# A change to a kernel

A Trainium2 kernel in raw Bass. Each change is traced through the code before it is run; then its result is given, and at the end why.

## The inputs

The reference program's inputs, by name, type and shape:

~~~text
L0_attn_x: float32 [32, 256, 128]
L0_attn_Wkqv: float32 [16, 128, 264]
L0_attn_bkqv: float32 [16, 264]
L0_attn_Wp: float32 [128, 128]
L0_attn_bp: float32 [128]
L0_ffn_gate_w: float32 [16, 128]
L0_ffn_e_bias: float32 [16]
L0_ffn_gate_proj: float32 [16, 64, 128]
L0_ffn_up_proj: float32 [16, 64, 128]
L0_ffn_down_proj: float32 [16, 128, 64]
L0_ffn_shared_gate_w: float32 [64, 128]
L0_ffn_shared_up_w: float32 [64, 128]
L0_ffn_shared_down_w: float32 [128, 64]
L1_attn_wq: float32 [128, 128]
L1_attn_wk: float32 [128, 128]
L1_attn_wv: float32 [128, 128]
L1_attn_wo: float32 [128, 128]
L1_ffn_w1: float32 [128, 512]
L1_ffn_b1: float32 [512]
L1_ffn_w2: float32 [512, 128]
L1_ffn_b2: float32 [128]
~~~

## The kernel

This version passes the check below. Parts that the changes do not touch are left out, as marked.

~~~python
from contextlib import ExitStack
import concourse.bass as bass
from concourse import mybir
ALU = mybir.AluOpType
ACT = mybir.ActivationFunctionType
F32 = mybir.dt.float32
BF16 = mybir.dt.bfloat16
F32R = mybir.dt.float32r
AX_X = mybir.AxisListType.X
P = 128
H = 16
DH = P // H
N = 256
TB = N // P
VW = DH + 1
LN_EPS = 1e-5
E = 16
# ... lines 18 to 26 left out
TC = CHUNK // P
WIDTH = 512
WB = WIDTH // P
# ... lines 30 to 33 left out
R_BP, R_EB, R_B2, R_WIDTH = 0, P, P + E, 2 * P + E
# ... lines 35 to 46 left out
    def sb(self, name, shape, dt=F32):
        return self.stack.enter_context(self.nc.sbuf_tensor(name, shape, dt))
# ... lines 49 to 52 left out
def load_and_fold(nc, io, keep, tiles):
    with ExitStack() as stack:
# ... lines 55 to 60 left out
        ones_row = m.sb("ones_row", [1, P])
# ... lines 62 to 77 left out
        x_in = [m.sem(f"x_in{half}") for half in range(2)]
# ... lines 79 to 107 left out
        job(DVE_COPY, P, R_WIDTH, [(slice(0, R_WIDTH), ones_row[:, :], bias_row[:, :])], keep.biases[:, :])
# ... lines 109 to 124 left out
        with nc.Block() as block:
            @block.sync
            def _(sp):
# ... lines 128 to 132 left out
                for dst, src in (
# ... lines 134 to 138 left out
                    (bias_row[:, R_B2:R_B2 + P], row("L1_ffn_b2")),
# ... lines 140 to 165 left out
            def _(pool):
                nc.gpsimd.memset(eps[:, :], LN_EPS).then_inc(eps_set, 1)
                nc.gpsimd.memset(ones_row[:, :], 1.0).then_inc(ones_set, 1)
                for g in range(H // 4):
                    flat = lambda part: part[:, 4 * g:4 * g + 4, :].rearrange("p a b -> p (a b)")
                    pool.wait_ge(read_by_act, by_act(turned + g))
                    nc.gpsimd.tensor_scalar(flat(keep.fold_hi), exact[:, g % 2, :], 1.0, 0.0, ALU.mult, ALU.add
# ... lines 173 to 177 left out
            def _(pe):
                pe.wait_ge(ident_in, 16)
                pe.wait_ge(consts_in, 16)
                for n, (kind, parts, cols, items, dst) in enumerate(jobs):
# ... lines 182 to 205 left out
                    for at, (c, lhsT, rhs) in enumerate(items):
                        if rhs is None:
# ... lines 208 to 303 left out
def causal_attention(nc, keep, batches):
    pairs = batches // 2
    PT = 2 * TB
# ... lines 307 to 315 left out
    with ExitStack() as stack:
# ... lines 317 to 407 left out
        def pe_values(pe, p, u, i):
# ... lines 409 to 416 left out
            for q in range(GH):
                nc.tensor.matmul(o_ps[q * ROWS:(q + 1) * ROWS, a * N:(a + 1) * N], v[:, i, a * TB, g * GH + q, :],
                                 pT[:, u % 2, q, 0:2, :], start=True, stop=False, skip_group_check=True)
            for q in range(GH):
                last = nc.tensor.matmul(o_ps[q * ROWS:(q + 1) * ROWS, a * N + P:(a + 1) * N],
                                        v[:, i, a * TB + 1, g * GH + q, :], pT[:, u % 2, q, 2, :], start=False,
                                        stop=True, skip_group_check=True)
# ... lines 424 to 471 left out
        def pool_round(hi, exact):
            nc.gpsimd.tensor_tensor(hi[:, 0:4], exact[:, 0:4], ones[:, :], ALU.mult)
            return nc.gpsimd.tensor_scalar(hi[:, 4:W2], exact[:, 4:W2], 1.0, 0.0, ALU.mult, ALU.add)
# ... lines 475 to 481 left out
        def pool_add_bias(pool, p):
            pool.wait_ge(xh_done, (p + 1) * PT)
            xs = keep.x[:, bass.ds(p * PT, PT), :]
            nc.gpsimd.tensor_tensor(xs, xs, keep.biases[:, R_BP:R_BP + P].unsqueeze(1).to_broadcast([P, PT, P]),
                                    ALU.add).then_inc(bp_added, 1)
# ... lines 487 to 501 left out
        def dve_max(dve, p, s):
# ... lines 503 to 508 left out
            for q in range(heads):
                scores = s_ps[kind][:, q * width:(q + 1) * width]
                last = nc.vector.tensor_tensor_reduce(out=scores, in0=scores, in1=keep.mask[:, N - width:N], scale=-1.0,
                                                      scalar=3.4e38, op0=ALU.add, op1=ALU.min,
# ... lines 513 to 528 left out
        def dve_normalise(dve, p, t):
# ... lines 530 to 534 left out
            nc.vector.tensor_tensor(attn[:, t, :].rearrange("p (h e) -> p h e", h=H), by_head[:, :, 0:DH],
                                    rec[:, t, :].unsqueeze(2).to_broadcast([P, H, DH]), ALU.mult
                                    ).then_inc(attn_done, 1)
        def dve_residual(dve, p):
            dve.wait_ge(proj_ready, p + 1)
            dve.wait_ge(bp_added, p + 1)
            xs = keep.x[:, bass.ds(p * PT, PT), :]
            nc.vector.tensor_tensor(xs, misc[:, :].rearrange("p (t d) -> p t d", t=PT), xs, ALU.add
# ... lines 543 to 562 left out
        END = pairs - 1
# ... lines 564 to 710 left out
def moe(nc, keep, tiles):
# ... lines 712 to 729 left out
    with ExitStack() as stack:
# ... lines 731 to 805 left out
        def pe_down(pe, n):
# ... lines 807 to 812 left out
            for t in range(TC):
                last = nc.tensor.matmul(y_ps[:, t * P:(t + 1) * P], inter[0:rows, q, t * P:(t + 1) * P],
                                        keep.downT[0:rows, j, :], start=(j == 0 and t == 0),
                                        stop=(j == BLOCKS - 1), skip_group_check=True)
# ... lines 817 to 853 left out
        def dve_route(dve, r, part):
# ... lines 855 to 860 left out
            def group_ranks(d):
# ... lines 862 to 864 left out
                then(v.tensor_tensor(grank[:, :, hi], grank[:, :, hi], gtest[:, :, lo], ALU.add))
# ... lines 866 to 868 left out
            if part == 0:
# ... lines 870 to 873 left out
                bias = keep.biases[:, R_EB:R_EB + E].unsqueeze(1).to_broadcast([P, T2, E])
                then(v.tensor_tensor(choice[:, :, :], score[:, :, :], bias, ALU.add))
                half = choice[:, :, :].rearrange("p t (q a) -> p (t q) a", a=2)
                hi2f = hi2[:, :, :, :].rearrange("p t g h -> p (t g h)")
                sum2f = sum2[:, :, :, :].rearrange("p t g h -> p (t g h)")
                v.tensor_tensor(hi2f, half[:, :, 0], half[:, :, 1], ALU.max)
                then(v.tensor_tensor(sum2f, half[:, :, 0], half[:, :, 1], ALU.add))
                hi2p = hi2[:, :, :, :].rearrange("p t g h -> p (t g) h")
                sum2p = sum2[:, :, :, :].rearrange("p t g h -> p (t g) h")
                v.tensor_tensor(gs, hi2p[:, :, 0], hi2p[:, :, 1], ALU.add)
                then(v.tensor_tensor(gt, sum2p[:, :, 0], sum2p[:, :, 1], ALU.max))
                then(v.tensor_tensor(gs, gs, gt, ALU.max))
                then(v.tensor_copy(grank[:, :, :], level[:, :].unsqueeze(1).to_broadcast([P, T2, NG])))
            elif part < NG:
                group_ranks(part)
            elif part == 4:
                then(v.tensor_scalar(gtest[:, :, :], grank[:, :, :], float(TOPK_GROUP), None, ALU.is_lt))
                grouped = choice[:, :, :].rearrange("p t (g a) -> p (t g) a", g=NG)
                then(v.tensor_tensor(grouped, grouped, gt.unsqueeze(2).to_broadcast([P, T2 * NG, EG]), ALU.mult))
# ... lines 893 to 895 left out
            elif part == 5:
                fourth = top[:, :, TOP_K - 1:TOP_K].to_broadcast([P, T2, E])
                v.tensor_tensor(above[:, :, :], choice[:, :, :], fourth, ALU.is_gt)
                then(v.tensor_tensor(tied[:, :, :], choice[:, :, :], fourth, ALU.is_equal))
            elif part == 6:
                v.tensor_reduce(total[:, :], above[:, :, :], AX_X, ALU.add)
                then(v.tensor_tensor_scan(out=nth[:, :], data0=run[:, :], data1=tied[:, :, :].rearrange("p t e -> p (t e)"),
                                          initial=0.0, op0=ALU.mult, op1=ALU.add))
                then(v.tensor_tensor(nths, nths, total[:, :].unsqueeze(2).to_broadcast([P, T2, E]), ALU.add))
                then(v.scalar_tensor_tensor(out=tied[:, :, :], in0=nths, scalar=float(TOP_K),
                                            in1=tied[:, :, :], op0=ALU.is_le, op1=ALU.mult))
            elif part == 7:
                then(v.tensor_tensor(above[:, :, :], above[:, :, :], tied[:, :, :], ALU.add))
                then(v.tensor_tensor(test[:, :, :], above[:, :, :], score[:, :, :], ALU.mult))
                then(v.tensor_reduce(total[:, :], test[:, :, :], AX_X, ALU.add))
            else:
                then(v.tensor_scalar(total[:, :], total[:, :], 1e-20, None, ALU.add))
                then(v.reciprocal(inv[:, :], total[:, :]))
                after(dve, w_turned, r)
                for i in range(2):
                    at = slice(i * TC, (i + 1) * TC)
                    last = v.scalar_tensor_tensor(out=weight[:, :, i, :], in0=test[:, at, :], scalar=SCALING,
                                                  in1=inv[:, at].unsqueeze(2).to_broadcast([P, TC, E]),
# ... lines 919 to 921 left out
        def dve_ahead(dve):
            for t in range(TC):
                n = TC + t
                nc.vector.tensor_scalar(xh[:, 1, t, :], keep.x[:, n, :], keep.rstd_col(n), keep.shift_col(n),
                                        ALU.mult, ALU.add).then_inc(ahead_done, 1)
            dve.wait_ge(xh_turned, 2)
            nc.vector.tensor_copy(xTs[:, 1, :], y_ps[:, :]).then_inc(ahead_done, 1)
        def dve_residual(dve, c):
            dve.wait_ge(down_done, (c + 1) * BLOCKS)
            xs = keep.x[:, c * TC:(c + 1) * TC, :]
            nc.vector.tensor_tensor(xs, y_ps[:, :].rearrange("p (t d) -> p t d", t=TC), xs, ALU.add).then_inc(res_done, 1)
# ... lines 933 to 940 left out
        with nc.Block() as block:
# ... lines 942 to 1040 left out
            def _(dve):
# ... lines 1042 to 1045 left out
                for n in range(LAST):
# ... lines 1047 to 1055 left out
                            dve.wait_ge(w_in[c % 2][j // PIECE], 32 * (c // 2 + 1))
                        dve.wait_ge(gated_done, product + 1)
                        after(dve, down_done, n - RING + 1)
                        nc.vector.tensor_tensor(inter[:, q, :], gated[:, j % 2, :], w_all[:, c % 2, j, :],
                                                ALU.mult).then_inc(inter_done, 1)
                    else:
                        dve.wait_ge(down_done, n - RING + 1)
                        nc.vector.tensor_tensor(inter[0:INTER, q, :], g_ps[q][INTER:P, :], act_g[INTER:P, q, :],
                                                ALU.mult).then_inc(inter_done, 1)
                    if j == 0 and c > 0:
                        dve_residual(dve, c - 1)
                    if j == 3 and c > 0:
                        dve_stats(dve, c - 1)
                    if j == 4 and c > 0:
                        dve_aggregate(dve, c - 1)
                    for of_pair, part in route_at.get(n, ()):
                        dve_route(dve, of_pair, part)
                dve_residual(dve, chunks - 1)
                dve_stats(dve, chunks - 1)
                dve_aggregate(dve, chunks - 1)
def hyperbolic_attention_and_mlp(nc, io, keep, y_dram, batches):
    GROUP = 4
    GROUPS = H // GROUP
    HP = H // 2
    PITCH = 64
    DROWS = 3 * DH + 4
    IROW, IROWS = 32, 6
    NORM_Q, NORM_K = 3 * DH, 3 * DH + 2
    W2 = 2 * N
# ... lines 1085 to 1096 stand in the diff
    with ExitStack() as stack:
        m = Names(nc, stack)
        xh = m.sb("xh3", [P, TB, P])
        xTs = m.sb("xTs3", [P, 2, N])
        sq = m.sb("sq", [P, TB, 2 * P])
        sides = m.sb("sides", [P, TB, 2, H])
        signs = m.sb("signs", [P, 2, TB, 2, H])
        rows = m.sb("rows", [P, 2, TB, H, PITCH], F32R)
        rowsT = m.sb("rowsT", [P, RING, 2, N], F32R)
        u = m.sb("u", [P, RING, 2 * W2])
        spare = m.sb("spare", [P, HP, 2 * W2])
        v = m.sb("v3", [P, TURN, TB, H, ROWS])
        o = m.sb("o3", [P, TURN, GROUPS, N])
        rec = m.sb("rec3", [P, TB, H])
        attn = m.sb("attn3", [P, TB, P])
        attnT = m.sb("attnT3", [P, N])
        part_stats = m.sb("part_stats3", [P, TURN, TB, 6])
        part_mv = m.sb("part_mv3", [P, TURN, TB, 2])
        eps = m.sb("eps4", [P, 1])
        std4 = m.sb("std4", [P, TURN, TB])
        rstd4 = m.sb("rstd4", [P, TURN, TB])
        xh4 = m.sb("xh4", [P, TURN, TB, P])
        hidden = m.sb("hidden", [P, WB, N])
        w1_rows = m.sb("w1_rows", [P, WIDTH])
        w1 = m.sb("w1", [P, WIDTH])
        w2 = m.sb("w2", [P, WB, P])
# ... lines 1123 to 1129 stand in the diff
        r_ps = [m.ps(f"r_ps{n}", [P, 512]) for n in range(2)]
        misc = m.ps("misc3", [P, 512])
        spread = lambda at, n, form, **by: r_ps[1][:, at:at + n].rearrange(form, **by)
        norm2 = spread(0, 64, "p (j s h) -> p j s h", s=2, h=H)
        gap = spread(64, 64, "p (j s h) -> p j s h", s=2, h=H)
        whole = spread(128, 64, "p (j s h) -> p j s h", s=2, h=H)
        inverse = spread(256, 128, "p (a j s h) -> p a j s h", a=2, s=2, h=H)
        far = spread(384, 64, "p (a j h) -> p a j h", a=2, h=H)
        S_ = m.sem
        zeroed, v_cleared, stats_done = S_("zeroed"), S_("v_cleared"), S_("stats_done3")
        var_done = S_("var_done3")
        xh_done, xh_turned, xT_done, qkv_ready = S_("xh_done3"), S_("xh_turned3"), S_("xT_done3"), S_("qkv_ready")
        hi_done, qkv_taken = S_("hi_done"), S_("qkv_taken")
        norm2_done, gap_done = S_("norm2_done"), S_("gap_done")
        sides_done, inverse_done, masked_done, far_done = S_("sides_done"), S_("inverse_done"), S_("masked_done"), S_("far_done")
        inv_hi_done, rows_done, rows_turned, rowsT_done = S_("inv_hi_done"), S_("rows_done"), S_("rows_turned"), [S_(f"rowsT_done{n}") for n in range(2)]
        pair_ready, dist_done, u_done = S_("pair_ready"), S_("dist_done"), S_("u_done")
        raised = S_("raised")
        prod_done, root_done, ln_done, w_done, pv_done = S_("prod_done"), S_("root_done"), S_("ln_done"), S_("w_done"), S_("pv_done3")
        sum_landed = [S_(f"sum_landed{n}") for n in range(HP // 2)]
        o_copied, o_turned, rec_done, attn_done = S_("o_copied3"), S_("o_turned3"), S_("rec_done3"), S_("attn_done3")
        attn_turned, attnT_done, proj_ready, res_done = S_("attn_turned3"), S_("attnT_done3"), S_("proj_ready3"), S_("res_done3")
# ... lines 1152 to 1157 stand in the diff
        def slot(i, p):
            return (i * HP + p) % RING
        def next_pair(b, p, one_after):
            if p + 1 < HP:
                return b, p + 1
            return (b + 1, 0) if one_after else None
        def pe_turn_x(pe, b):
            pe.wait_ge(xh_done, (b + 1) * TB)
            after(pe, res_done, b - 3)
            after(pe, hi_done, b * TB)
            after(pe, qkv_taken, b * TB)
            for j in range(TB):
                last = nc.tensor.transpose(misc[:, j * P:(j + 1) * P], xh[:, j, :], keep.ident)
            last.then_inc(xh_turned, 1)
        def pe_qkv(pe, b, j):
            pe.wait_ge(xT_done, b + 1)
            after(pe, hi_done, b * TB + j)
            after(pe, qkv_taken, b * TB + j)
            nc.tensor.matmul(misc[:, 0:3 * P], xTs[:, 0, j * P:(j + 1) * P], keep.qkvoT[:, 0:3, :], start=True,
                             stop=True).then_inc(qkv_ready, 1)
        def pe_turn_rows(pe, b, p):
            if p == 0:
                pe.wait_ge(rows_done, b + 1)
                after(pe, relu_done, 2 * (b - 4) - 1)
            after(pe, rowsT_done[p % 2], b * (HP // 2) + p // 2)
            for side in range(2):
                for j in range(TB):
                    at = (side * TB + j) * P
                    src = rows[:, side, j, 2 * p:2 * p + 2, :].rearrange("p h f -> p (h f)").bitcast(F32)
                    last = nc.tensor.transpose(r_ps[p % 2][:, at:at + P], src, keep.ident)
            last.then_inc(rows_turned, 1)
        def pe_pairs(pe, b, p, i):
            pe.wait_ge(rowsT_done[p % 2], b * (HP // 2) + p // 2 + 1)
            after(pe, dist_done, b * HP + p)
            after(pe, u_done, b * HP + p)
# ... lines 1193 to 1201 left out
        def pe_values(pe, b, g, i):
            pe.wait_ge(w_done, b * HP + 2 * g + 2)
# ... lines 1204 to 1209 left out
            for j in range(TB):
                for q in range(GROUP):
                    out = o_ps[q * ROWS:(q + 1) * ROWS, (g % 2) * N:(g % 2 + 1) * N]
                    at = q % 2 * W2 + j * N
                    last = nc.tensor.matmul(out, v[:, i, j, g * GROUP + q, :],
                                            u[:, slot(i, 2 * g + q // 2), at:at + N],
                                            start=(j == 0), stop=(j == TB - 1), skip_group_check=True)
# ... lines 1217 to 1234 left out
                                        keep.qkvoT[:, 3, :], start=True, stop=True)
            last.then_inc(proj_ready, 1)
        def pe_keep_busy(count):
            for n in range(count):
                nc.tensor.matmul(o_ps[:, N:2 * N], keep.ident, keep.qkvoT[:, 0:2, :], start=True, stop=True,
                                 skip_group_check=True)
        def pe_fold_w1(pe):
            pe.wait_ge(weights_in, 16 * 5)
            nc.tensor.matmul(o_ps[:, :], zsum[:, :], w1_rows[:, :], start=True, stop=False)
            nc.tensor.matmul(o_ps[:, :], last_row[:, :], b1_row[:, :], start=False, stop=True).then_inc(w1_ready, 1)
        def pe_turn_x4(pe, b, i, to, into):
            pe.wait_ge(xh4_done, (b + 1) * TB)
            for j in range(TB):
                last = nc.tensor.transpose(to[:, into + j * P:into + (j + 1) * P], xh4[:, i, j, :], keep.ident)
            last.then_inc(x4_turned, 1)
        def pe_hidden(pe, b, half, rows_read):
            if half == 0:
                pe.wait_ge(w1_folded, 1)
            pe.wait_ge(rowsT_done[half], rows_read)
            after(pe, relu_done, 2 * b - 1 + half)
            for n in range(HW):
                w = half * HW + n
                last = nc.tensor.matmul(r_ps[half][:, n * N:(n + 1) * N], w1[:, w * P:(w + 1) * P], xTs[:, 1, :], start=True,
                                        stop=True)
            last.then_inc(h_ready, 1)
        def pe_y(pe, b, copies):
            pe.wait_ge(o_copied, copies)
            pe.wait_ge(relu_done, 2 * (b + 1))
            after(pe, y_done, b)
# ... lines 1264 to 1273 stand in the diff
            for j in range(TB):
                t = b * TB + j
                nc.scalar.activation(xh[:, j, :], keep.x[:, t, :], ACT.Identity, bias=keep.shift_col(t),
                                     scale=keep.rstd_col(t)).then_inc(xh_done, 1)
        def act_xT(act, b):
            act.wait_ge(xh_turned, b + 1)
            after(act, qkv_ready, b * TB)
            nc.scalar.copy(xTs[:, 0, :], misc[:, 0:N]).then_inc(xT_done, 1)
        def act_both_xT(act, b, b4):
            act.wait_ge(xh_turned, b + 1)
            act.wait_ge(x4_turned, b4 + 1)
            after(act, qkv_ready, b * TB)
            after(act, h_ready, 2 * b4)
            nc.scalar.copy(xTs[:, :, :].rearrange("p s n -> p (s n)"), misc[:, :]).then_inc(xT_done, 1)
        def act_hi(act, b, j):
            act.wait_ge(qkv_ready, b * TB + j + 1)
            after(act, rows_turned, b * HP)
            after(act, norm2_done, b)
            by_head = lambda n: misc[:, n * P:(n + 1) * P].rearrange("p (h e) -> p h e", h=H)
            twice = lambda n: by_head(n).unsqueeze(2).to_broadcast([P, H, 2, DH])
            first = rows[:, 0, j, :, 0:2 * DH].rearrange("p h (n e) -> p h n e", n=2)
            apart = rows[:, 1, j, :, 0:4 * DH].rearrange("p h (n e) -> p h n e", n=2)[:, :, :, 0:DH]
            nc.scalar.activation(first, twice(0), ACT.Copy, scale=-4.0)
            nc.scalar.activation(apart, twice(1), ACT.Copy)
            nc.scalar.activation(sq[:, j, :], misc[:, 0:2 * P], ACT.Square).then_inc(hi_done, 1)
        def copy_rows(engine, b, p, i):
            engine.wait_ge(rows_turned, b * HP + p + 1)
            after(engine, pair_ready, b * HP + p - RING + 1)
            dst = rowsT[:, slot(i, p), :, :].rearrange("p s n -> p (s n)")
            src = r_ps[p % 2][:, :]
            ins = nc.scalar.copy(dst, src) if engine is nc.scalar else nc.vector.tensor_copy(dst, src)
            ins.then_inc(rowsT_done[p % 2], 1)
        def act_roots(act, b, p, i):
# ... lines 1307 to 1310 left out
            else:
                act.wait_ge(u_done, b * HP + p + 1)
# ... lines 1313 to 1316 left out
        def act_weights(act, b, p, i, logarithm):
            pair = u[:, slot(i, p), :]
            whole = p in PRODUCTS
            if logarithm:
                wait_sum(act, b, p)
                nc.scalar.activation(pair, pair, ACT.Ln, bias=1.0 if whole else 0.0).then_inc(ln_done, 1)
            else:
                act.wait_ge(ln_done, b * HP + p + 1)
                nc.scalar.activation(pair, pair, ACT.Exp, scale=-1.0 if whole else -2.0).then_inc(w_done, 1)
# ... lines 1326 to 1337 left out
            act.wait_ge(x4_turned, b + 1)
            after(act, h_ready, 2 * b)
            nc.scalar.copy(xTs[:, 1, :], at).then_inc(late_xT4_done, 1)
        def act_relu(act, b, half):
            act.wait_ge(h_ready, 2 * b + half + 1)
            after(act, y_ready, b)
            dst = hidden[:, half * HW:(half + 1) * HW, :].rearrange("p w n -> p (w n)")
            nc.scalar.activation(dst, r_ps[half][:, :], ACT.Relu).then_inc(relu_done, 1)
        def pool_sum(pool, b, p, i):
            pool.wait_ge(root_done, b * HP + p + 2)
            at = slot(i, p)
            nc.gpsimd.dma_start(u[:, at:at + 2, :], spare[:, p:p + 2, :], accum_op=ALU.add).then_inc(sum_landed[p // 2], 16)
        def pool_product(pool, b, p, i):
            pool.wait_ge(u_done, b * HP + p + 1)
            wait_sum(pool, b - 1, p)
            n = b * len(PRODUCTS) + PRODUCTS.index(p)
            pair, extra = u[:, slot(i, p), :], spare[:, p, :]
            nc.gpsimd.tensor_scalar(extra, pair, 1.0, 2.0, ALU.mult, ALU.add).then_inc(raised, 1)
            pool.wait_ge(raised, n + 1)
            nc.gpsimd.tensor_tensor(extra, extra, pair, ALU.mult).then_inc(prod_done, 1)
        def pool_norm(pool, b):
            pool.wait_ge(xh_turned, b)
            for j in range(TB):
                t = b * TB + j
                nc.gpsimd.tensor_scalar(xh[:, j, :], keep.x[:, t, :], keep.rstd_col(t), keep.shift_col(t),
                                        ALU.mult, ALU.add).then_inc(xh_done, 1)
        def pool_norm4(pool, b, i):
            pool.wait_ge(rstd4_done, b + 1)
            after(pool, x4_turned, b - TURN + 1)
# ... lines 1367 to 1372 stand in the diff
            after(dve, pv_done, (b - TURN + 1) * GROUPS)
            by_head = lambda n: misc[:, n * P:(n + 1) * P].rearrange("p (h e) -> p h e", h=H)
            vec.scalar_tensor_tensor(out=rows[:, 0, j, :, 2 * DH:3 * DH], in0=by_head(0), scalar=-4.0,
                                     in1=rows[:, 0, j, :, 0:DH], op0=ALU.mult, op1=ALU.subtract)
            vec.tensor_tensor(rows[:, 1, j, :, DH:2 * DH], by_head(1), rows[:, 1, j, :, 0:DH], ALU.subtract)
            vec.tensor_copy(v[:, i, j, :, 0:DH], by_head(2)).then_inc(qkv_taken, 1)
        def dve_features(dve, b):
            vec = nc.vector
            vec.tensor_reduce(r_ps[1][:, 0:64],
                              sq[:, :, :].rearrange("p j (g e) -> p (j g) e", e=DH), AX_X, ALU.add).then_inc(norm2_done, 1)
            dve.wait_ge(norm2_done, b + 1)
            vec.tensor_scalar(gap, norm2, -1.0, 1.0, ALU.mult, ALU.add).then_inc(gap_done, 1)
            vec.tensor_scalar(rows[:, 0, :, :, NORM_Q], norm2[:, :, 0, :], 2.0, None, ALU.mult)
            vec.tensor_scalar(rows[:, 1, :, :, NORM_K], norm2[:, :, 1, :], 2.0, None, ALU.mult).then_inc(gap_done, 1)
            dve.wait_ge(gap_done, 2 * b + 1)
            vec.tensor_scalar(sides[:, :, :, :], gap, -1.0, TINY, ALU.mult, ALU.max).then_inc(sides_done, 1)
            vec.tensor_scalar(signs[:, 0], gap, 0.0, None, ALU.is_ge)
            vec.tensor_scalar(signs[:, 1], gap, 0.0, None, ALU.is_lt).then_inc(sides_done, 1)
            dve.wait_ge(sides_done, 3 * b + 1)
            vec.tensor_tensor(sides[:, :, :, :], gap, sides[:, :, :, :], ALU.max).then_inc(sides_done, 1)
            dve.wait_ge(gap_done, 2 * b + 2)
            for side, at in ((0, NORM_Q), (1, NORM_K)):
                vec.scalar_tensor_tensor(out=rows[:, side, :, :, at + 1], in0=norm2[:, :, side, :], scalar=2.0,
                                         in1=rows[:, side, :, :, at], op0=ALU.mult, op1=ALU.subtract)
            dve.wait_ge(sides_done, 3 * (b + 1))
            vec.reciprocal(whole, sides[:, :, :, :]).then_inc(inverse_done, 1)
        def dve_features_end(dve, b):
            vec = nc.vector
            dve.wait_ge(inverse_done, b + 1)
            vec.tensor_tensor(inverse, whole.unsqueeze(1).to_broadcast([P, 2, TB, 2, H]), signs[:, :, :, :, :], ALU.mult
                              ).then_inc(masked_done, 1)
            dve.wait_ge(masked_done, b + 1)
            for a in range(2):
                ins = vec.scalar_tensor_tensor(out=far[:, a, :, :], in0=signs[:, 1 - a, :, 1, :], scalar=BIG,
                                               in1=inverse[:, a, :, 1, :], op0=ALU.mult, op1=ALU.add)
# ... lines 1408 to 1419 left out
        def dve_distances(dve, b, p, i):
            dve.wait_ge(pair_ready, b * HP + p + 1)
            after(dve, pv_done, b * GROUPS + p // 2 - RING // 2 + 1)
            nc.vector.tensor_scalar(u[:, slot(i, p), :], d_ps[:, :], 0.0, None, ALU.max).then_inc(dist_done, 1)
        def dve_ratio(dve, b, p, i):
            dve.wait_ge(dist_done, b * HP + p + 1)
            nc.vector.scalar_tensor_tensor(out=u[:, slot(i, p), :], in0=i_ps[:, :], scalar=1.0 / DEN_MIN,
                                           in1=u[:, slot(i, p), :], op0=ALU.min, op1=ALU.mult).then_inc(u_done, 1)
        def dve_copy_o(dve, b, n, i):
            dve.wait_ge(pv_done, b * GROUPS + 2 * n + 2)
            after(dve, o_turned, (b - TURN + 1) * TB)
            nc.vector.tensor_copy(o[:, i, 2 * n:2 * n + 2, :], o_ps[:, :].rearrange("p (g n) -> p g n", g=2)
                                  ).then_inc(o_copied, 1)
        def dve_normalise(dve, b, j):
            dve.wait_ge(o_turned, b * TB + j + 1)
            ov = misc[:, :].rearrange("p (h r) -> p h r", h=H)
            nc.vector.reciprocal(rec[:, j, :], ov[:, :, DH]).then_inc(rec_done, 1)
            dve.wait_ge(rec_done, b * TB + j + 1)
            after(dve, attn_turned, b)
            nc.vector.tensor_tensor(attn[:, j, :].rearrange("p (h e) -> p h e", h=H), ov[:, :, 0:DH],
                                    rec[:, j, :].unsqueeze(2).to_broadcast([P, H, DH]), ALU.mult
                                    ).then_inc(attn_done, 1)
        def dve_residual(dve, b):
            dve.wait_ge(proj_ready, b + 1)
            xs = keep.x[:, bass.ds(b * TB, TB), :]
            nc.vector.tensor_tensor(xs, misc[:, N:2 * N].rearrange("p (t d) -> p t d", t=TB), xs, ALU.add
                                    ).then_inc(res_done, 1)
        def dve_stats(b, i):
            for j in range(TB):
                nc.vector.bn_stats(part_stats[:, i, j, :], keep.x[:, b * TB + j, :]).then_inc(stats_done, 1)
        def dve_aggregate(b, i):
            for j in range(TB):
                nc.vector.bn_aggr(part_mv[:, i, j, :], part_stats[:, i, j, :]).then_inc(var_done, 1)
        def dve_rstd4(dve, b, i):
# ... lines 1454 to 1459 stand in the diff
                                    ).then_inc(y_done, 1)
        def over_batches(engine, body):
            def turn(r, some):
                for i in range(some):
                    b = TURN * r + i
                    known = isinstance(b, int)
                    before = lambda n: not known or b >= n
                    behind = lambda n: not known or b + n < batches
                    body(b, i, before(1), before(2), before(3), before(4), before(5), behind(1), behind(2))
            whole = batches // TURN
            for r in range(2):
                turn(r, TURN)
            with engine.Fori(2, whole) as r:
                turn(r, TURN)
            turn(whole, batches % TURN)
        def written_out(body):
            for b in range(batches):
                body(b, b % TURN, b >= 1, b >= 2, b >= 3, b >= 4, b >= 5, b + 1 < batches, b + 2 < batches)
        END = batches - 1
        with nc.Block() as block:
            @block.tensor
            def _(pe):
                pe_turn_x(pe, 0)
                for j in range(TB):
                    pe_qkv(pe, 0, j)
                for p in range(EARLY_ROWS):
                    pe_turn_rows(pe, 0, p)
                pe_pairs(pe, 0, 0, 0)
                pe_fold_w1(pe)
                def body(b, i, one_before, two_before, three_before, four_before, five_before, one_after, two_after):
                    for p in range(HP):
                        following = next_pair(b, p, one_after)
                        if following:
                            pe_pairs(pe, *following, i if p + 1 < HP else (i + 1) % TURN)
                        if one_after and p == 0:
                            pe_turn_x(pe, b + 1)
                        if four_before and p == 0:
                            if not one_after:
                                pe.wait_ge(res_done, b - 2)
                            pe_turn_x4(pe, b - 4, (i - 4) % TURN, misc, N)
                        if one_after and p == 1:
                            pe_qkv(pe, b + 1, 0)
                        for r in {0: (5, 6), 1: (7,)}.get(p, ()):
                            pe_turn_rows(pe, b, r)
                        if four_before and p == HIDDEN_AT[1]:
                            pe_hidden(pe, b - 4, 1, (b + 1) * (HP // 2))
                        if one_before and p in VALUES_AT:
                            pe_keep_busy(BUSY_AHEAD.get(p, 0))
                            pe_values(pe, b - 1, VALUES_AT.index(p), (i - 1) % TURN)
# ... lines 1509 to 1515 stand in the diff
                                pe_turn_o(pe, b - 2, p - BACK_AT, (i - 2) % TURN, b + 2 if one_after else batches)
                            if p == ATTN_AT:
                                pe_turn_attn(pe, b - 2)
# ... lines 1519 to 1525 stand in the diff
                                pe.wait_ge(o_copied, 2 * b)
                            pe_keep_busy(BUSY_BEHIND.get(p, 0))
                        if five_before and p == 0:
                            pe_y(pe, b - 5, 2 * (b - 1))
                        if four_before and p == HIDDEN_AT[0]:
                            if not one_after:
                                pe.wait_ge(late_xT4_done, 1)
                            pe_hidden(pe, b - 4, 0, (b + 1) * (HP // 2))
                over_batches(pe, body)
                after(pe, res_done, END - 1)
                def turn_o(b, j):
                    pe_turn_o(pe, b, j, b % TURN, batches)
                def hidden_of(b):
                    pe.wait_ge(late_xT4_done, b - END + 5)
                    for half in range(2):
                        pe_hidden(pe, b, half, batches * (HP // 2))
                def turn_x4(b):
                    after(pe, rowsT_done[0], batches * (HP // 2))
                    after(pe, relu_done, 2 * b)
                    pe_turn_x4(pe, b, b % TURN, r_ps[0], 0)
                copies = 2 * batches
                pe_y(pe, END - 4, copies - 2)
                for j in range(TB):
                    turn_o(END - 1, j)
                turn_x4(END - 3)
                pe_turn_attn(pe, END - 1)
                hidden_of(END - 3)
                pe_project(pe, END - 1)
                pe_y(pe, END - 3, copies - 2)
                after(pe, y_done, END - 2)
                for g in range(GROUPS):
                    pe_values(pe, END, g, END % TURN)
                after(pe, res_done, END)
                turn_o(END, 0)
                turn_x4(END - 2)
                turn_o(END, 1)
                pe_turn_attn(pe, END)
                hidden_of(END - 2)
                pe_project(pe, END)
                turn_x4(END - 1)
                pe_y(pe, END - 2, copies)
                hidden_of(END - 1)
                turn_x4(END)
                pe_y(pe, END - 1, copies)
                hidden_of(END)
                pe_y(pe, END, copies)
            @block.scalar
            def _(act):
                act_norm(act, 0)
                act_xT(act, 0)
                act_norm(act, 1)
                act.wait_ge(zeroed, 4)
                for j in range(TB):
# ... lines 1579 to 1588 stand in the diff
                        nc.scalar.preload_act_table_set("natural_log_exp_and_others")
                    if one_after:
                        if four_before:
                            act_both_xT(act, b + 1, b - 4)
                        else:
                            act_xT(act, b + 1)
                    elif four_before:
# ... lines 1596 to 1607 stand in the diff
                        act_roots(act, b, p, i)
                        if two_before and p == 5:
                            act_attnT(act, b - 2)
                        if one_after and p == 4:
                            copy_rows(act, b + 1, ROWS_BY_SCALAR[0], (i + 1) % TURN)
                over_batches(act, body)
                nc.scalar.preload_act_table_set("natural_log_exp_and_others")
                act_late_xT4(act, END - 3, r_ps[0][:, 0:N])
                for p in range(0, HP, 2):
                    weights(END, END % TURN, p)
                    if p == 0:
                        for half in range(2):
                            act_relu(act, END - 3, half)
                        act_attnT(act, END - 1)
                nc.scalar.preload_act_table_set("sqrt_and_others")
                for b in (END - 2, END - 1):
                    act_std4(act, b, b % TURN)
                act_late_xT4(act, END - 2, r_ps[0][:, 0:N])
                act_attnT(act, END)
                for half in range(2):
                    act_relu(act, END - 2, half)
                act_late_xT4(act, END - 1, r_ps[0][:, 0:N])
                for half in range(2):
                    act_relu(act, END - 1, half)
                act_std4(act, END, END % TURN)
                act_late_xT4(act, END, r_ps[0][:, 0:N])
                for half in range(2):
                    act_relu(act, END, half)
            @block.gpsimd
            def _(pool):
                nc.gpsimd.memset(rows[:, :, :, :, :].bitcast(F32), 0.0).then_inc(v_cleared, 1)
                nc.gpsimd.memset(v[:, :, :, :, DH:ROWS], 0.0).then_inc(v_cleared, 1)
                pool.wait_ge(v_cleared, 2)
                nc.gpsimd.memset(rows[:, 0, :, :, NORM_K:NORM_K + 2].bitcast(F32), 1.0).then_inc(zeroed, 1)
# ... lines 1642 to 1662 stand in the diff
            def _(dve):
                dve.wait_ge(zeroed, 4)
                for j in range(TB):
                    dve_lo(dve, 0, j, 0)
                dve_features(dve, 0)
                dve_features_end(dve, 0)
                for p in (1, 2):
                    copy_rows(dve, 0, p, 0)
                dve_distances(dve, 0, 0, 0)
                def body(b, i, one_before, two_before, three_before, four_before, five_before, one_after, two_after):
                    for p in range(HP):
                        if p == 3 and three_before:
                            dve.wait_ge(res_done, b - 2)
                        if p == 4 and three_before:
                            dve.wait_ge(stats_done, (b - 2) * TB)
                        dve_ratio(dve, b, p, i)
                        if p == 0 and three_before:
# ... lines 1680 to 1686 stand in the diff
                        if p == 4 and three_before:
                            dve_aggregate(b - 3, i)
                        if p == 6 and three_before:
                            dve_rstd4(dve, b - 3, i)
                        if one_before and p == 4:
                            dve_copy_o(dve, b - 1, 0, (i - 1) % TURN)
# ... lines 1693 to 1699 stand in the diff
                        if two_before and BACK_AT + 1 <= p < BACK_AT + 1 + TB:
                            dve_normalise(dve, b - 2, p - BACK_AT - 1)
                        if one_before and p == 6:
                            dve_copy_o(dve, b - 1, 1, (i - 1) % TURN)
                        if one_after and p == 7:
                            for r in (1, 2):
                                copy_rows(dve, b + 1, r, (i + 1) % TURN)
                        following = next_pair(b, p, one_after)
                        if following:
                            dve_distances(dve, *following, i if p + 1 < HP else (i + 1) % TURN)
                over_batches(dve, body)
                last = lambda b: b % TURN
                def dve_moments(b):
                    dve.wait_ge(res_done, b + 1)
                    dve_stats(b, last(b))
                    dve.wait_ge(stats_done, (b + 1) * TB)
                    dve_aggregate(b, last(b))
                dve_residual(dve, END - 2)
                dve_y(dve, END - 4)
                dve_moments(END - 2)
                for j in range(TB):
                    dve_normalise(dve, END - 1, j)
                dve_residual(dve, END - 1)
                dve_moments(END - 1)
                dve_y(dve, END - 3)
                for n in range(2):
                    dve_copy_o(dve, END, n, last(END))
                for b in (END - 2, END - 1):
                    dve_rstd4(dve, b, last(b))
# ... lines 1729 to 1737 left out
            def _(sp):
# ... lines 1739 to 1743 left out
                sp.dma_start(w2[:, :, :], io["L1_ffn_w2"].rearrange("(w p) d -> p w d", p=P)).then_inc(weights_in, 16)
# ... lines 1745 to 1749 left out
class Kept:
    def __init__(self, m, tiles):
# ... lines 1752 to 1758 left out
        self.biases = m.sb("biases", [P, R_WIDTH])
# ... lines 1760 to 1777 left out
        keep = Kept(Names(nc, stack), tiles)
# ... lines 1779 to 1827 left out
~~~

## The check

Each version is built for the chip and then run in the instruction-level simulator with its race detector on. The run must end, and the outputs must be finite and agree with the reference within bounds. A version can fail by a data race, a semaphore race, a deadlock, NaN or inf, wrong values, a read of memory that it has not written, or a refusal by the build. The simulator fills memory that was never written with NaN and refuses most reads of bytes that still belong to an earlier tile.

## Change 1, to the kernel above

~~~diff
--- before.py
+++ after.py
@@ -1085,12 +1085,13 @@
     RING = 12
     TURN = 3
     PRODUCTS = (0, 1, 2, 3, 4, 5)
-    SUMS_BEHIND = {5: (0, 2, 4, 6)}
+    SUMS_BEHIND = {5: (0, 2, 4)}
     ROWS_BY_SCALAR = (0, 3)
     EARLY_ROWS = 5
     VALUES_AT = (2, 3, 4, 5)
     BACK_AT, ATTN_AT, PROJECT_AT = 4, 6, 7
     HIDDEN_AT = (1, 3)
+    FEATURES_AT = 5
     BUSY_AHEAD, BUSY_BEHIND = {5: 1}, {4: 4, 7: 1}
     HW = WB // 2
     NORM_BEHIND, NORM4_BEHIND = 2, 5
@@ -1123,7 +1124,6 @@
         b1_row = m.sb("b1_row", [1, WIDTH])
         zsum = m.sb("zsum4", [P, P])
         last_row = m.sb("last_row4", [1, P])
-        ones_row = m.sb("ones_row4", [1, P])
         d_ps = m.ps("d_ps", [P, 2 * W2])
         i_ps = m.ps("i_ps", [P, 2 * W2])
         o_ps = m.ps("o_ps3", [P, 512])
@@ -1152,6 +1152,7 @@
         weights_in, w1_ready, w1_folded, rows_set = S_("weights_in4"), S_("w1_ready"), S_("w1_folded"), S_("rows_set4")
         std4_done, rstd4_done, xh4_done, x4_turned = S_("std4_done"), S_("rstd4_done"), S_("xh4_done"), S_("x4_turned")
         late_xT4_done, h_ready, relu_done = S_("late_xT4_done"), S_("h_ready"), S_("relu_done")
+        b2_added = S_("b2_added")
         y_ready, y_done, y_stored = S_("y_ready"), S_("y_done"), S_("y_stored")
         def wait_sum(engine, b, p):
             after(engine, sum_landed[p // 2], 16 * (b + 1))
@@ -1264,10 +1265,8 @@
             for j in range(TB):
                 out = o_ps[:, N + j * P:N + (j + 1) * P]
                 for w in range(WB):
-                    nc.tensor.matmul(out, hidden[:, w, j * P:(j + 1) * P], w2[:, w, :], start=(j == 0 and w == 0),
-                                     stop=False, skip_group_check=True)
-                last = nc.tensor.matmul(out, ones_row[:, :], keep.biases[0:1, R_B2:R_B2 + P], start=False, stop=True,
-                                        skip_group_check=True)
+                    last = nc.tensor.matmul(out, hidden[:, w, j * P:(j + 1) * P], w2[:, w, :], start=(j == 0 and w == 0),
+                                            stop=(w == WB - 1), skip_group_check=True)
             last.then_inc(y_ready, 1)
         def act_norm(act, b):
             after(act, xh_turned, b)
@@ -1367,6 +1366,10 @@
             for j in range(TB):
                 nc.gpsimd.tensor_scalar(xh4[:, i, j, 0:P - 1], keep.x[:, b * TB + j, 0:P - 1], part_mv[:, i, j, 0:1],
                                         rstd4[:, i, j:j + 1], ALU.subtract, ALU.mult).then_inc(xh4_done, 1)
+            pool.wait_ge(xh4_done, (b + 1) * TB)
+            xs = keep.x[:, b * TB:(b + 1) * TB, :]
+            nc.gpsimd.tensor_tensor(xs, xs, keep.biases[:, R_B2:R_B2 + P].unsqueeze(1).to_broadcast([P, TB, P]), ALU.add
+                                    ).then_inc(b2_added, 1)
         def dve_lo(dve, b, j, i):
             vec = nc.vector
             dve.wait_ge(hi_done, b * TB + j + 1)
@@ -1454,6 +1457,7 @@
             dve.wait_ge(std4_done, b + 1)
             nc.vector.reciprocal(rstd4[:, i, :], std4[:, i, :]).then_inc(rstd4_done, 1)
         def dve_y(dve, b):
+            dve.wait_ge(b2_added, b + 1)
             dve.wait_ge(y_ready, b + 1)
             xs = keep.x[:, bass.ds(b * TB, TB), :]
             nc.vector.tensor_tensor(xs, o_ps[:, N:2 * N].rearrange("p (t d) -> p t d", t=TB), xs, ALU.add
@@ -1509,7 +1513,7 @@
                         if one_after:
                             if p == 2:
                                 pe_qkv(pe, b + 1, 1)
-                            for r in {5: (0,), 6: (1,), 7: (3,)}.get(p, ()):
+                            for r in {6: (0,), 7: (2, 3)}.get(p, ()):
                                 pe_turn_rows(pe, b + 1, r)
                         if two_before:
                             if BACK_AT <= p < BACK_AT + TB:
@@ -1519,7 +1523,7 @@
                             if p == PROJECT_AT:
                                 pe_project(pe, b - 2)
                         if one_after:
-                            for r in {6: (2,), 7: (4,)}.get(p, ()):
+                            for r in {6: (1,), 7: (4,)}.get(p, ()):
                                 pe_turn_rows(pe, b + 1, r)
                         if one_before:
                             if p == HP - 1:
@@ -1579,10 +1583,13 @@
                     act_hi(act, 0, j)
                 copy_rows(act, 0, ROWS_BY_SCALAR[0], 0)
                 act_fold_w1(act)
-                def weights(b, i, p):
-                    for logarithm in (True, False):
-                        for n in range(2):
-                            act_weights(act, b, p + n, i, logarithm)
+                def weights(b, i, p, relu_of=None):
+                    for n in range(2):
+                        act_weights(act, b, p + n, i, True)
+                    if relu_of is not None:
+                        act_relu(act, relu_of, 1)
+                    for n in range(2):
+                        act_weights(act, b, p + n, i, False)
                 def body(b, i, one_before, two_before, three_before, four_before, five_before, one_after, two_after):
                     copy_rows(act, b, ROWS_BY_SCALAR[1], i)
                     if one_before:
@@ -1596,12 +1603,11 @@
                         act_late_xT4(act, b - 4, misc[:, N:2 * N])
                     for p in range(0, HP, 2):
                         if one_before:
-                            weights(b - 1, (i - 1) % TURN, p)
+                            weights(b - 1, (i - 1) % TURN, p, b - 4 if four_before and p == 4 else None)
                         if one_after and p in (0, 2):
                             act_hi(act, b + 1, p // 2)
                         if four_before and p == 2:
-                            for half in range(2):
-                                act_relu(act, b - 4, half)
+                            act_relu(act, b - 4, 0)
                     if three_before:
                         act_std4(act, b - 3, i)
                     for p in range(HP):
@@ -1642,21 +1648,23 @@
                 nc.gpsimd.memset(rows[:, 1, :, :, NORM_Q:NORM_Q + 2].bitcast(F32), 1.0).then_inc(zeroed, 1)
                 nc.gpsimd.memset(v[:, :, :, :, DH:VW], 1.0).then_inc(zeroed, 2)
                 nc.gpsimd.memset(eps[:, :], LN_EPS).then_inc(rows_set, 1)
-                nc.gpsimd.memset(ones_row[:, :], 1.0)
                 nc.gpsimd.memset(xh4[:, :, :, :], 1.0).then_inc(rows_set, 1)
                 pool.wait_ge(rows_set, 2)
                 def body(b, i, one_before, two_before, three_before, four_before, five_before, one_after, two_after):
                     for p in PRODUCTS:
                         pool_product(pool, b, p, i)
+                        if p == 0 and one_before:
+                            pool_sum(pool, b - 1, HP - 2, (i - 1) % TURN)
                         if p == NORM_BEHIND and two_after:
                             pool_norm(pool, b + 2)
+                        for n in SUMS_BEHIND.get(p, ()):
+                            pool_sum(pool, b, n, i)
                         if p == NORM4_BEHIND and three_before:
                             pool_norm4(pool, b - 3, i)
-                        for n in SUMS_BEHIND.get(p, ()):
-                            pool_sum(pool, b, n, i)
                 written_out(body)
                 for b in (END - 2, END - 1, END):
                     pool_norm4(pool, b, b % TURN)
+                pool_sum(pool, END, HP - 2, END % TURN)
                 for p in range(0, HP, 2):
                     wait_sum(pool, END, p)
             @block.vector
@@ -1680,7 +1688,7 @@
                             dve_residual(dve, b - 3)
                         for r in {0: (4,), 1: (5, 6), 2: (7,)}.get(p, ()):
                             copy_rows(dve, b, r, i)
-                        if p == 1 and five_before:
+                        if p == 2 and five_before:
                             dve_y(dve, b - 5)
                         if p == 3 and three_before:
                             dve_stats(b - 3, i)
@@ -1693,7 +1701,7 @@
                         if one_after:
                             if p in (2, 4):
                                 dve_lo(dve, b + 1, p // 2 - 1, (i + 1) % TURN)
-                            if p == 4:
+                            if p == FEATURES_AT:
                                 after(dve, relu_done, 2 * (b - 3))
                                 dve_features(dve, b + 1)
                                 dve_features_end(dve, b + 1)
~~~

### Trace

1. The hunks in order.
 - Constants: `SUMS_BEHIND` loses 6; `FEATURES_AT = 5` is new.
 - `ones_row4` is removed.
 - Semaphore `b2_added` is new.
 - `pe_y`: the ones-row matmul into `o_ps[:, N:2N]` goes, and the stop flag moves to `w == WB - 1`.
 - `pool_norm4`: a wait on `xh4_done` and an in-place add of `keep.biases[:, R_B2:]` to `keep.x`.
 - `dve_y`: waits on `b2_added`.
 - PE body: row turns of batch b+1 go from p = 5, 6, 7 to p = 6, 7 (`r_ps`).
 - ACT: `act_relu(…, 1)` moves between Ln and Exp of pairs 4 and 5.
 - Pool: `pool_sum` of pair 6 moves to the next batch's p = 0, with a last one after the `pool_norm4` tail; the sums now precede `pool_norm4`.
 - DVE: `dve_y` goes from p = 1 to p = 2, and the features from p = 4 to `FEATURES_AT`.

2. Does the removal of `ones_row4` leave a reader or an unmet count? The fifth matmul was its only printed reader. `rows_set` still gets one increment from `eps` and one from `xh4`, so `pool.wait_ge(rows_set, 2)` is met. The `ones_row` in `load_and_fold` is a different tensor. Closed.

3. Is the accumulation in `pe_y` sound? Only j = 0, w = 0 has start; j = 1 writes disjoint columns whose bits were cleared by that start. This is the case the Trainium skill's PSUM page allows: the first matmul clears the bank's bits and later groups overwrite. The flag moves with `stop` only. Closed.

4. Is the bias add legal and ordered? `keep.biases` is `[P, R_WIDTH]`, with `R_B2 = 144` and `R_WIDTH = 272`. `job(DVE_COPY, P, R_WIDTH, … ones_row, bias_row …)` fills all partitions. Both operands are in SBUF, legal for GpSimd. `xs` of batch b is read by `dve_stats`, then come aggregate, std4 and rstd4, and Pool waits `rstd4_done` first. The reads by its own two `tensor_scalar` instructions are closed by `pool.wait_ge(xh4_done, (b + 1) * TB)`. `dve_y` waits `b2_added >= b + 1`, one increment per batch in batch order. In body b, `dve_y(b-5)` needs b-4 increments, and Pool's body b-2 made that one. No race.

5. Do the moved row turns cycle? In body b at p = 6, row 0 waits `rows_done >= b + 2` from DVE at p = 5, which needs `relu_done >= 2(b-3)`. ACT gives the second of those inside weights(b-1, 4), needing `h_ready` from PE at p = 3, which precedes p = 6. Row 1 in `r_ps[1]` follows `rows_done`, hence the last feature reads. At p = 7, row 2 needs `rowsT_done[0] >= 4(b+1)+1`, ACT's copy of row 0 after root 4. Row 3 needs row 1 copied by DVE at its p = 7, already turned at PE p = 6. Row 4 needs row 2, turned before row 3. No cycle.

6. The relu between Ln and Exp: `act_relu(b-4, 1)` waits `h_ready >= 2(b-4)+2` and `y_ready >= b-4`. PE issues `pe_hidden(…, 1)` at p = 3 ahead of its values, which need only `w_done` for pairs 2 and 3. Those come from weights p = 2, earlier on ACT. Met. `dve_y` at p = 2 needs `y_ready` from PE's p = 0, also earlier.

7. Pair 6's sum in the loop. For b = 1, Pool runs `pool_product(1, 0)` (`u_done >= 9`, from DVE's p = 0), then `pool_sum(0, 6)` with `root_done >= 8`, given at the end of ACT's body 0. ACT's weights(0, 6) in body 1 waits `sum_landed[3] >= 16`. DVE's first ratio of body 1 does not need weights(0, 6), so this advances. `slot(0, 6) = 6`, `slot(1, 6) = 2`, `slot(2, 6) = 10`; each takes two of 12 slots without wrapping. A middle b behaves alike. The loop leaves `sum_landed[3]` at 16·END, as body END summed only batch END-1.

8. Moving the sums of 0, 2, 4 ahead of `pool_norm4`: `pool_sum(b, 4)` waits `root_done >= 8b + 6`, which ACT's roots give after `act_std4` in body b. `pool_norm4(b-3)` waits for DVE's p = 6. Neither returns to Pool for anything later in body b. Closed.

9. The Pool tail: what does each item need? The order is
 `for b in (END - 2, END - 1, END): pool_norm4(pool, b, b % TURN)` and then
 `pool_sum(pool, END, HP - 2, END % TURN)`.
 The first call waits `rstd4_done >= END - 1`. Body END has given `rstd4_done` up to batch END-3, value END-2. The next increment is `dve_rstd4(END - 2)` in the DVE tail.

10. Can that increment come? In `dve_rstd4`, `dve.wait_ge(std4_done, b + 1)` asks for `std4_done >= END - 1`. ACT's body END did `act_std4(END - 3)`. The next is in the ACT tail, `for b in (END - 2, END - 1): act_std4(act, b, b % TURN)`, which stands after `for p in range(0, HP, 2): weights(END, END % TURN, p)`.

11. Can ACT pass that loop? At p = 6, `act_weights(…, True)` calls `wait_sum(act, END, 6)`, that is `after(engine, sum_landed[3], 16 * (END + 1))`. Step 7 leaves 16·END. The only missing increment is `pool_sum(END, 6)`, behind Pool's `pool_norm4(END - 2)`. So Pool waits for DVE, DVE for ACT, and ACT for Pool.

12. Is there another way out? `sum_landed` is incremented only in `pool_sum`, and the old `SUMS_BEHIND` issued pair 6 inside body END, ahead of the tail. DVE is held even earlier: `dve_copy_o(END, 1)` precedes the `dve_rstd4` loop and waits `pv_done` for group 3, which needs `w_done` of pairs 6 and 7 of END. The GpSimd queue is strict FIFO by the Trainium skill's PSUM page, and the waits stand in Pool's stream, so the sum cannot overtake. The wait ring holds on every schedule.

13. Weighing: the bias add, the row turns, the relu move and the in-loop sum close on their waits. The end of the run does not: `sum_landed[3]` never reaches 16·(END+1). The forecast is a deadlock in the tail, certain on every schedule, with no earlier fault found in the printed lines.

Verdict before the run: it deadlocks (chance of passing: 3 in 100).

### Result

The version deadlocked.

~~~text
DeadlockException: Deadlock detected!
simulate(): machine quiescent with 44 timeline(s) still parked — deadlock:
  core 0 I-14827: parked on SemWait { wait: SyncWait { sync_type: semaphore, id: 224, ant_name: Some("w_done"), wait_mode: sem_ge_imm, wait_value: Some(256), wait_reg: None }, receive_overhead_ns: 29 }
  core 0 I-16044: parked on SemWait { wait: SyncWait { sync_type: semaphore, id: 229, ant_name: Some("sum_landed3"), wait_mode: sem_ge_imm, wait_value: Some(512), wait_reg: None }, receive_overhead_ns: 8 }
[cut]
~~~

## Trying a fix

Steps 9 to 11 found it. `sum_landed3` at 512 is ACT's 16·(END+1) with END = 31; `w_done` at 256 is `pe_values` of END, g = 3. The printed message is cut. The repair must issue pair 6's last sum before Pool's tail waits on `rstd4_done`.

~~~diff
--- before.py
+++ after.py
@@ -1663,7 +1663,7 @@
                             pool_norm4(pool, b - 3, i)
                 written_out(body)
+                pool_sum(pool, END, HP - 2, END % TURN)
                 for b in (END - 2, END - 1, END):
                     pool_norm4(pool, b, b % TURN)
-                pool_sum(pool, END, HP - 2, END % TURN)
                 for p in range(0, HP, 2):
                     wait_sum(pool, END, p)
~~~

The sum now waits only for `root_done` at 8·END + 8 = 256, which ACT gives at the end of body END, before its tail. ACT then passes `sum_landed3`, finishes the weights and reaches `act_std4`, which frees DVE and Pool's norms. Counts and space stay the same. The remaining risk is a fault in the tail or in left-out waits on `o_ps` that the deadlock hid; the printed waits show none. Chance of passing: 88 in 100.

The patched version passed the check.

The pass confirms that issuing `pool_sum(pool, END, HP - 2, END % TURN)` before the tail's `pool_norm4` calls breaks the ring, and that the deadlock hid no second fault in this check; the patched version was not run on a chip. It cures the fault and gives up no part of the change. The forecast's placing of `root_done` 256 at the end of body END rests on the left-out increment in `act_roots`. No run tested the other hunks alone.

## Why change 1 failed

The rule: a wait holds everything behind it in Pool's stream, so the sum that ACT's tail needs may not stand behind a wait that is met only after ACT's tail has had that sum. It comes from the code and from the strict GpSimd FIFO that the Trainium skill's PSUM page gives. Before the change, `SUMS_BEHIND` held 6, which issued the last sum inside body END. A chip would hang too: the same waits can never be met (not run).

The trace in hindsight. The forecast was right. Steps 9 to 12 decided it and hold: Pool's tail order, the `std4_done` chain, the `wait_sum` at 16·(END+1), and the absence of another incrementer. Step 12 also places DVE's first halt at `dve_copy_o`, before the `dve_rstd4` wait of step 10. Steps 5, 7 and 8 lean on left-out lines: the body of `act_roots` and the increment of `rows_done`. The patched version keeps the bias add, the row turns, the relu move and the in-loop sum, so the check accepts them together.

To carry over. When a per-batch operation is deferred into the next loop trip, check its last instance after the loop: nothing placed ahead of it on the same queue may wait, through other engines, for the increment that this last instance gives.
